# Pass 2 reworked: piecewise loads and normalisation, two activation spans per half, all message copies on ScalarE, a four-deep one-hot ring, reordered PE and DVE pair steps

A Trainium2 kernel in raw Bass, reviewed for correctness before it was run.

## The reference

~~~python
import numpy as np
import jax
import jax.numpy as jnp
def _softmax(x, axis=-1):
    return jax.nn.softmax(x, axis=axis)
def _gelu(x):
    return jax.nn.gelu(x, approximate=True)
def _silu(x):
    return jax.nn.silu(x)
def _sigmoid(x):
    return jax.nn.sigmoid(x)
def _layernorm(x, axis=-1, eps=1e-05):
    m = jnp.mean(x, axis=axis, keepdims=True)
    v = jnp.var(x, axis=axis, keepdims=True)
    return (x - m) / jnp.sqrt(v + eps)
def _scatter_add(tgt, idx, src, axis=0):
    return tgt.at[idx].add(src)
def _segment_sum(src, seg, n):
    return jax.ops.segment_sum(src, seg, n)
kernel_name = 'mk_gnn_resnorm_d1_gnn_r8_38a1e5'
def setup_inputs(seed: int=0):
    np.random.seed(seed)
    _w = jnp.asarray
    def _rec_inputs():
        import jax
        import jax.numpy as jnp
        _gk = jax.random.key(seed)
        x = -0.0005121 + 1.001 * jax.random.normal(jax.random.fold_in(_gk, 1), (12500, 64), jnp.float32)
        src = jax.random.randint(jax.random.fold_in(_gk, 2), (400000,), 0, 12500, jnp.int32)
        dst = jnp.minimum((12500 * jax.random.uniform(jax.random.fold_in(_gk, 3), (400000,)) ** 2.0).astype(jnp.int32), 99999)
        _o = jnp.argsort(dst, stable=True)
        src = src[_o]
        dst = dst[_o]
        edge_attr_64 = -8.16379e-05 + 0.999858 * jax.random.normal(jax.random.fold_in(_gk, 12), (400000, 64), jnp.float32)
        return (x, src, dst, edge_attr_64)
    x, src, dst, edge_attr_64 = _rec_inputs()
    def _L0_gnn_setup():
        import jax, jax.numpy as jnp
        import numpy as np
        BN_EPS = 1e-05
        def _batchnorm(x, gamma, beta):
            mean = jnp.mean(x, axis=0)
            var = jnp.mean(jnp.square(x - mean), axis=0)
            return (x - mean) * jax.lax.rsqrt(var + BN_EPS) * gamma + beta
        key = jax.random.key(seed)
        ks = jax.random.split(key, 6)
        N, E, D_atom, D_nbr = (6250, 200000, 64, 64)
        d_in, d_out = (2 * D_atom + D_nbr, 2 * D_atom)
        return {'atom_in_fea': jax.random.normal(ks[0], (N, D_atom), dtype=jnp.float32), 'nbr_fea': jax.random.normal(ks[1], (E, D_nbr), dtype=jnp.float32), 'edge_src': jax.random.randint(ks[2], (E,), 0, N), 'edge_dst': jax.random.randint(ks[3], (E,), 0, N), 'W': jax.random.normal(ks[4], (d_in, d_out), dtype=jnp.float32) * (1.0 / np.sqrt(d_in)), 'b': jax.random.normal(ks[5], (d_out,), dtype=jnp.float32) * 0.01, 'bn1_gamma': jnp.ones((d_out,), dtype=jnp.float32), 'bn1_beta': jnp.zeros((d_out,), dtype=jnp.float32), 'bn2_gamma': jnp.ones((D_atom,), dtype=jnp.float32), 'bn2_beta': jnp.zeros((D_atom,), dtype=jnp.float32)}
    _L0_gnn_all = _L0_gnn_setup()
    _L0_gnn_in = {k: v for k, v in _L0_gnn_all.items() if k in ('W', 'b', 'bn1_gamma', 'bn1_beta', 'bn2_gamma', 'bn2_beta')}
    del _L0_gnn_all
    return {'x': x, 'src': src, 'dst': dst, 'edge_attr_64': edge_attr_64, 'L0_gnn_W': _L0_gnn_in['W'], 'L0_gnn_b': _L0_gnn_in['b'], 'L0_gnn_bn1_gamma': _L0_gnn_in['bn1_gamma'], 'L0_gnn_bn1_beta': _L0_gnn_in['bn1_beta'], 'L0_gnn_bn2_gamma': _L0_gnn_in['bn2_gamma'], 'L0_gnn_bn2_beta': _L0_gnn_in['bn2_beta']}
def reference(x, src, dst, edge_attr_64, L0_gnn_W, L0_gnn_b, L0_gnn_bn1_gamma, L0_gnn_bn1_beta, L0_gnn_bn2_gamma, L0_gnn_bn2_beta):
    import jax
    import jax.numpy as jnp
    def _L0_gnn_ref(atom_in_fea, nbr_fea, edge_src, edge_dst, W, b, bn1_gamma, bn1_beta, bn2_gamma, bn2_beta):
        import jax, jax.numpy as jnp
        import numpy as np
        BN_EPS = 1e-05
        def _batchnorm(x, gamma, beta):
            mean = jnp.mean(x, axis=0)
            var = jnp.mean(jnp.square(x - mean), axis=0)
            return (x - mean) * jax.lax.rsqrt(var + BN_EPS) * gamma + beta
        N, D = atom_in_fea.shape
        total_fea = jnp.concatenate([atom_in_fea[edge_src], atom_in_fea[edge_dst], nbr_fea], axis=1)
        total_fea = _batchnorm(total_fea @ W + b, bn1_gamma, bn1_beta)
        filter_fea, core_fea = jnp.split(total_fea, 2, axis=1)
        nbr_msg = jax.nn.sigmoid(filter_fea) * jax.nn.softplus(core_fea)
        atom_update = jax.ops.segment_sum(nbr_msg, edge_dst, num_segments=N)
        atom_update = _batchnorm(atom_update, bn2_gamma, bn2_beta)
        return jax.nn.softplus(atom_in_fea + atom_update)
    x = _layernorm(x + _L0_gnn_ref(x, edge_attr_64, src, dst, L0_gnn_W, L0_gnn_b, L0_gnn_bn1_gamma, L0_gnn_bn1_beta, L0_gnn_bn2_gamma, L0_gnn_bn2_beta), axis=-1)
    return x
_drawn_inputs = setup_inputs
def setup_inputs(seed=0):
    import zlib
    import numpy as np
    out = dict(_drawn_inputs(seed))
    spreads = {'L0_gnn_bn1_gamma': (1.0, 0.6),
     'L0_gnn_bn1_beta': (0.0, 2.0),
     'L0_gnn_bn2_gamma': (1.0, 0.2),
     'L0_gnn_bn2_beta': (0.0, 0.1)}
    factors = {'edge_attr_64': 2.749, 'L0_gnn_b': 64.0}
    for name, (base, spread) in spreads.items():
        noise = np.random.default_rng([zlib.crc32(name.encode()), seed]).standard_normal(out[name].shape)
        drawn = base * np.exp(spread * noise) if base else spread * noise
        out[name] = jnp.asarray(drawn.astype(out[name].dtype))
    for name, factor in factors.items():
        out[name] = (out[name] * factor).astype(out[name].dtype)
    return out
~~~

## The kernel before

This version passed the check below.

Parts that the change does not touch are left out, as marked.

~~~python
from contextlib import ExitStack
import numpy as np
import concourse.bass as bass
from concourse import mybir
F32 = mybir.dt.float32
BF16 = mybir.dt.bfloat16
I32 = mybir.dt.int32
ALU = mybir.AluOpType
ACT = mybir.ActivationFunctionType
AX_X = mybir.AxisListType.X
P = 128
D = 64
Z = 2 * D
TILE = 128
TPC = 5
CH = TPC * TILE
HALF = CH // 2
BANK = 512
SLOTS = 5
WIN = 64
PARTS = 3
GROUP = 4
PPH = 6
EPS = 1e-5
EXP_LN_SET = "natural_log_exp_and_others"
SP_CAP = 30.0
def sizes(n_nodes, n_edges):
    chunks = n_edges // CH
    assert chunks * CH == n_edges and chunks % SLOTS == 0
    blocks = -(-n_nodes // P)
    groups = -(-(n_nodes - 1 + WIN) // (GROUP * P))
    groups += groups % 2
    pairs = -(-chunks // 2)
    return chunks, blocks, groups, pairs
def build_program(nc, a, out):
    n_nodes = a["x"].shape[0]
    n_edges = a["src_cols"].shape[1] * TILE
    chunks, blocks, groups, pairs = sizes(n_nodes, n_edges)
    tiles = chunks * TPC
    pair_tiles = 2 * pairs * TPC
    steps = chunks // SLOTS
    max_row = n_nodes - 1
    node_cols = max(blocks * P, n_nodes + WIN)
    idx_groups = -(-chunks // P)
    assert chunks % idx_groups == 0 and n_nodes % 2 == 0
    per_group = chunks // idx_groups
    table = nc.dram_tensor("dst_table", (groups * GROUP * P, PARTS * Z), BF16, kind="Internal").ap()
    z_gate = nc.dram_tensor("z_gate", (2 * pairs * D, CH), F32, kind="Internal").ap()
    z_core = nc.dram_tensor("z_core", (2 * pairs * D, CH), F32, kind="Internal").ap()
    keep = ExitStack()
    with keep:
        def sb_in(ctx, name, shape, dt=F32):
            return ctx.enter_context(nc.sbuf_tensor(name, shape, dt))
        def sem(name):
            return keep.enter_context(nc.semaphore(name))
# ... lines 56 to 58 left out
        dst_local = sb_in(keep, "dst_local", [P, pair_tiles])
        base_i = sb_in(keep, "base_i", [P, 2 * pairs], I32)
        unfit = sb_in(keep, "unfit", [1, 1], I32)
        affine = sb_in(keep, "affine", [P, 2])
# ... lines 63 to 65 left out
        nodes(nc, a, out, sem, keep, sb_in, locals())
    return nc
def pass1(nc, a, sem, keep, sb_in, g):
    chunks, groups, pairs, tiles, steps = g["chunks"], g["groups"], g["pairs"], g["tiles"], g["steps"]
    pair_tiles, max_row, idx_groups, per_group = g["pair_tiles"], g["max_row"], g["idx_groups"], g["per_group"]
    table, z_gate, z_core = g["table"], g["z_gate"], g["z_core"]
    ident, iota_row, dst_f, dst_local, base_i = g["ident"], g["iota_row"], g["dst_f"], g["dst_local"], g["base_i"]
    unfit, affine = g["unfit"], g["affine"]
    halves = 2 * chunks
    ctx = ExitStack()
    with ctx:
        def sb(name, shape, dt=F32):
            return sb_in(ctx, name, shape, dt)
        def ps(name, shape):
            return ctx.enter_context(nc.psum_tensor(name, shape, F32))
# ... lines 81 to 94 left out
        x_group = sb("x_group", [D, 2, GROUP * P])
        rest = sb("rest", [P, 2, GROUP * Z])
        parts = sb("parts", [P, 2, GROUP, PARTS, Z], BF16)
        src_idx = sb("src_idx", [P, SLOTS, TPC], I32)
# ... lines 99 to 102 left out
        x_dst_t = sb("x_dst_t", [D, CH])
        window = sb("window", [WIN, SLOTS, PARTS * Z], BF16)
        onehot_t = sb("onehot_t", [WIN, SLOTS, CH], BF16)
        z_out = sb("z_out", [P, SLOTS, CH])
        stats = sb("stats", [P, 6 * halves])
# ... lines 108 to 159 left out
        N_CONSTS = 9
# ... lines 161 to 163 left out
        def _(sp):
# ... lines 165 to 182 left out
            if 2 * pairs > chunks:
                sp.wait_ge(zero_made, 1)
                sp.dma_start(z_gate[chunks * D:, :], zero[:, :]).then_inc(pad_stored, 16)
                sp.dma_start(z_core[chunks * D:, :], zero[:, :]).then_inc(pad_stored, 16)
            for k in range(2):
                sp.wait_ge(table_stored[k], 16 * (groups // 2))
            sp.wait_ge(unfit_known, 1)
            def load_chunk(i, j, first):
                c = i * SLOTS + j
                if not first:
                    sp.wait_ge(z_done, c - SLOTS + 1)
                sp.dma_start(feats[D:P, j, :], a["edge_chunks"][bass.ds(c * D, D), :]).then_inc(edges_loaded[j], 16)
                row = sp.value_load(base_i[0:1, bass.ds(c, 1)], min_val=0, max_val=max_row)
                sp.dma_start(window[:, j, :], table[bass.ds(row, WIN), :]).then_inc(window_loaded[j], 16)
            with sp.If(flag(sp) < 1):
                for j in range(SLOTS):
# ... lines 199 to 202 left out
            with sp.Else():
                with sp.Fori(0, chunks) as c:
                    sp.wait_ge(any_idx, c + 1)
                    sp.dma_start(feats[D:P, 0, :], a["edge_chunks"][bass.ds(c * D, D), :]).then_inc(any_edges, 16)
                    sp.wait_ge(any_z_copied, c + 1)
                    sp.dma_start(z_gate[bass.ds(c * D, D), :], z_out[0:D, 0, :]).then_inc(any_stored, 16)
                    sp.dma_start(z_core[bass.ds(c * D, D), :], z_out[D:P, 0, :]).then_inc(any_stored, 16)
                sp.wait_ge(any_stored, 32 * chunks)
            if 2 * pairs > chunks:
                sp.wait_ge(pad_stored, 32)
        @block.gpsimd
        def _(pool):
            nc.gpsimd.memset(zero[:, :], 0.0).then_inc(zero_made, 1)
            pool.wait_ge(unfit_known, 1)
            def gather(rows, idx, done):
                pool.sem_inc(gathers_due, 1)
                for t in range(TPC):
                    pool.indirect_dma_start(
                        rows[:, t * D:(t + 1) * D], None, a["x"],
                        bass.IndirectOffsetOnAxis(ap=idx[:, t:t + 1], axis=0)).then_inc(done, 16)
            def gather_chunk(i, j, first):
                c = i * SLOTS + j
                pool.wait_ge(idx_copied, c + 1)
                if not first:
                    pool.wait_ge(xt_done, c - SLOTS + 1)
                gather(x_src[:, j, :], src_idx[:, j, :], src_gathered[j])
            with pool.If(flag(pool) < 1):
# ... lines 230 to 234 left out
            with pool.Else():
                with pool.Fori(0, chunks) as c:
                    pool.wait_ge(any_idx, c + 1)
                    gather(x_src[:, 0, :], src_idx[:, 0, :], any_gathered)
                    gather(x_dst[:, :], dst_idx[:, :], any_gathered)
            pool.wait_ge(affine_step, 3)
            nc.gpsimd.tensor_tensor(small[:, 2:3], small[:, 0:1], small[:, 1:2], ALU.pow).then_inc(affine_step, 1)
        @block.vector
        def _(dve):
            done = [0]
            def step(ins):
                done[0] += 1
                ins.then_inc(window_step, 1)
                dve.wait_ge(window_step, done[0])
            step(nc.vector.memset(dst_f[:, :], -1.0))
            step(nc.vector.memset(dst_local[:, :], -1.0))
# ... lines 251 to 324 left out
            with dve.Else():
                def any_chunk(c, first):
                    if not first:
                        dve.wait_ge(any_stats, c)
                    nc.vector.tensor_copy(src_idx[:, 0, :], src_all[:, bass.ds(c * TPC, TPC)])\
                        .then_inc(window_step, 1)
                    dve.wait_ge(window_step, done[0] + 1 + c)
                    nc.vector.tensor_copy(dst_idx[:, :], dst_i[:, bass.ds(c * TPC, TPC)]).then_inc(any_idx, 1)
                    dve.wait_ge(any_turned, c + 1)
                    nc.vector.tensor_copy(x_dst_t[:, :], dst_ps[0:D, 0:CH]).then_inc(any_dst_copied, 1)
# ... lines 335 to 344 left out
            dve.wait_ge(affine_step, 1)
            nc.vector.tensor_scalar(small[:, 0:1], moments[:, 1:2], EPS, None, ALU.add).then_inc(affine_step, 1)
            nc.vector.memset(small[:, 1:2], -0.5).then_inc(affine_step, 1)
            dve.wait_ge(affine_step, 4)
# ... lines 349 to 355 left out
        def _(pe):
# ... lines 357 to 421 left out
            with pe.If(flag(pe) < 1):
# ... lines 423 to 426 left out
                with pe.Fori(1, steps) as i:
                    for j in range(SLOTS):
                        prepare(i, j, False)
                        if j == 0:
                            form_z(i - 1, SLOTS - 1, False)
                        else:
                            form_z(i, j - 1, False)
                form_z(steps - 1, SLOTS - 1, False)
                pe.wait_ge(z_done, chunks)
            with pe.Else():
                with pe.Fori(0, chunks) as c:
# ... lines 438 to 443 left out
                    for h in range(2):
                        cols = slice(h * HALF, (h + 1) * HALF)
                        nc.tensor.matmul(z_halves[:, h, :], w_both[:, :], feats[:, 0, cols], start=True, stop=False)
                        last = nc.tensor.matmul(z_halves[:, h, :], w_dst[:, :], x_dst_t[:, cols],
# ... lines 448 to 451 left out
        def _(act):
            def table_group(i, k, first):
                n = 2 * i + k
                act.wait_ge(table_product, n + 1)
                if not first:
                    act.wait_ge(table_stored[k], 16 * i)
                nc.scalar.activation(parts[:, k, :, 0, :], pre_ps[:, k, :].rearrange("p (b z) -> p b z", z=Z),
                                     ACT.Copy).then_inc(part_hi, 1)
                act.wait_ge(part_rest, n + 1)
                nc.scalar.activation(parts[:, k, :, 1, :], rest[:, k, :].rearrange("p (b z) -> p b z", z=Z),
                                     ACT.Copy).then_inc(part_mid, 1)
                act.wait_ge(part_lo, n + 1)
                act.dma_start(table[bass.ds(n * GROUP * P, GROUP * P), :].rearrange("(b p) f -> p b f", p=P),
                              parts[:, k, :, :, :].rearrange("p b s z -> p b (s z)")).then_inc(table_stored[k], 16)
            for k in range(2):
# ... lines 467 to 472 left out
            def copy_features(i, j, first):
                c = i * SLOTS + j
                act.wait_ge(xt_done, c + 1)
                if not first:
                    act.wait_ge(z_done, c - SLOTS + 1)
                nc.scalar.activation(feats[0:D, j, :], xt_ps[0:D, 0:CH], ACT.Copy).then_inc(xt_copied, 1)
            def copy_z(i, j, first):
                c = i * SLOTS + j
                act.wait_ge(z_done, c + 1)
                if not first:
                    act.wait_ge(z_stored[j], 32 * i)
                    act.wait_ge(stats_done, c - SLOTS + 1)
                nc.scalar.activation(z_out[:, j, :].rearrange("p (h n) -> p h n", n=HALF), z_halves,
                                     ACT.Identity, bias=bias[:, 0:1]).then_inc(z_copied, 1)
                act.wait_ge(z_copied, c + 1)
                act.dma_start(z_gate[bass.ds(c * D, D), :], z_out[0:D, j, :]).then_inc(z_stored[j], 16)
                act.dma_start(z_core[bass.ds(c * D, D), :], z_out[D:P, j, :]).then_inc(z_stored[j], 16)
            with act.If(flag(act) < 1):
                copy_features(0, 0, True)
# ... lines 492 to 494 left out
                with act.Fori(1, steps) as i:
                    for j in range(SLOTS):
                        copy_features(i, j, False)
                        if j == 0:
                            copy_z(i - 1, SLOTS - 1, False)
                        else:
                            copy_z(i, j - 1, False)
                copy_z(steps - 1, SLOTS - 1, False)
                for j in range(SLOTS):
                    act.wait_ge(z_stored[j], 32 * steps)
            with act.Else():
                def any_chunk(c, first):
                    act.wait_ge(any_turned, c + 1)
                    nc.scalar.activation(feats[0:D, 0, :], xt_ps[0:D, 0:CH], ACT.Copy).then_inc(any_src_copied, 1)
                    act.wait_ge(any_z, c + 1)
                    if not first:
                        act.wait_ge(any_stored, 32 * c)
                    nc.scalar.activation(z_out[:, 0, :].rearrange("p (h n) -> p h n", n=HALF), z_halves,
# ... lines 513 to 517 left out
def pass2(nc, a, sem, keep, sb_in, g):
    pairs, blocks, max_row = g["pairs"], g["blocks"], g["max_row"]
    z_gate, z_core = g["z_gate"], g["z_core"]
    ident, iota_row, dst_f, dst_local, base_i = g["ident"], g["iota_row"], g["dst_f"], g["dst_local"], g["base_i"]
    unfit, affine, sums = g["unfit"], g["affine"], g["sums"]
    body = 2 * PPH
    loops = pairs // body
    left = pairs - loops * body
    assert loops >= 1 and left <= PPH
    ptiles = 2 * TPC
    RING = 3
    ctx = ExitStack()
    with ctx:
        def sb(name, shape, dt=F32):
            return sb_in(ctx, name, shape, dt)
        def ps(name, shape):
            return ctx.enter_context(nc.psum_tensor(name, shape, F32))
        gate = sb("gate", [P, 2, PPH * CH])
        core = sb("core", [P, 2, PPH * CH])
        soft = sb("soft", [P, 2, PPH * CH])
        message = sb("message", [P, RING, CH])
        onehot = sb("onehot", [P, RING, ptiles, WIN])
        gate_affine = sb("gate_affine", [P, 2])
        core_affine = sb("core_affine", [P, 2])
        any_local = sb("any_local", [P, TPC])
        turn_ps = ps("turn_ps", [P, RING, 2 * BANK])
        sum_ps = ps("sum_ps", [P, 2, BANK])
        affine_loaded = sem("affine_loaded")
        sums_zero = sem("sums_zero")
        gate_loaded = [sem(f"gate_loaded{s}") for s in range(2)]
        core_loaded = [sem(f"core_loaded{s}") for s in range(2)]
        sigmoid_done = sem("sigmoid_done")
        norms_due = sem("norms_due")
        normed = sem("normed")
        capped = sem("capped")
        exp_done = sem("exp_done")
        log_done = sem("log_done")
        softplus_done = sem("softplus_done")
        product_done = sem("product_done")
        turned = sem("turned")
        copied_by_dve = sem("copied_by_dve")
        copied_by_act = sem("copied_by_act")
        onehot_made = sem("onehot_made")
        summed = sem("summed")
        sums_added = sem("sums_added")
        any_pair = sem("any_pair")
        any_local_made = sem("any_local_made")
        any_onehot = sem("any_onehot")
        any_summed = sem("any_summed")
        any_added = sem("any_added")
        DVE_COPIES = [0, 3]
        ACT_COPIES = [p for p in range(PPH) if p not in DVE_COPIES]
        def copied(half, p):
            own, mine = (copied_by_dve, DVE_COPIES) if p in DVE_COPIES else (copied_by_act, ACT_COPIES)
            return own, half * len(mine) + mine.index(p) + 1
        def place(i, k):
            return 2 * i + k // PPH, k % PPH
        block = ctx.enter_context(nc.Block())
        def flag(eng):
            return eng.value_load(unfit[0:1, 0:1], min_val=0, max_val=1)
        @block.sync
        def _(sp):
            for h in range(2):
                rows = slice(h * D, (h + 1) * D)
                sp.dma_start(gate_affine[rows, :], affine[0:D, :]).then_inc(affine_loaded, 16)
                sp.dma_start(core_affine[rows, :], affine[D:P, :]).then_inc(affine_loaded, 16)
            def load_half(i, s, n, first):
                half = 2 * i + s
                if not first:
                    sp.wait_ge(product_done, (half - 1) * PPH)
                for buf, z, done in ((gate, z_gate, gate_loaded), (core, z_core, core_loaded)):
                    sp.dma_start(buf[:, s, 0:n * CH].rearrange("p (k n) -> p k n", n=CH),
                                 z[bass.ds(half * PPH * P, n * P), :].rearrange("(k p) n -> p k n", p=P))\
                        .then_inc(done[s], 16)
            with sp.If(flag(sp) < 1):
                for s in range(2):
                    load_half(0, s, PPH, True)
                with sp.Fori(1, loops) as i:
                    for s in range(2):
                        load_half(i, s, PPH, False)
                if left:
                    load_half(loops, 0, left, False)
                sp.wait_ge(product_done, pairs)
            with sp.Else():
                def any_load(u, first):
                    if not first:
                        sp.wait_ge(any_pair, u)
                    sp.dma_start(gate[:, 0, 0:CH], z_gate[bass.ds(u * P, P), :]).then_inc(gate_loaded[0], 16)
                    sp.dma_start(core[:, 0, 0:CH], z_core[bass.ds(u * P, P), :]).then_inc(core_loaded[0], 16)
                any_load(0, True)
                with sp.Fori(1, pairs) as u:
                    any_load(u, False)
                sp.wait_ge(any_pair, pairs)
            sp.wait_ge(affine_loaded, 64)
        @block.gpsimd
        def _(pool):
            pool.wait_ge(affine_loaded, 64)
            def norm(s, n):
                cols = slice(0, n * CH)
                pool.sem_inc(norms_due, 1)
                nc.gpsimd.tensor_scalar(core[:, s, cols], core[:, s, cols], core_affine[:, 0:1],
                                        core_affine[:, 1:2], ALU.mult, ALU.add).then_inc(normed, 1)
            def cap(s, n, half):
                cols = slice(0, n * CH)
                pool.wait_ge(normed, half + 1)
                pool.sem_inc(norms_due, 1)
                nc.gpsimd.tensor_scalar(soft[:, s, cols], core[:, s, cols], SP_CAP, None, ALU.min)\
                    .then_inc(capped, 1)
            def norm_half(i, s, n, first):
                half = 2 * i + s
                pool.wait_ge(core_loaded[s], 16 * (i + 1))
                norm(s, n)
                if not first:
                    pool.wait_ge(turned, (half - 1) * PPH)
                cap(s, n, half)
            with pool.If(flag(pool) < 1):
                for s in range(2):
                    norm_half(0, s, PPH, True)
                with pool.Fori(1, loops) as i:
                    for s in range(2):
                        norm_half(i, s, PPH, False)
                if left:
                    norm_half(loops, 0, left, False)
            with pool.Else():
                with pool.Fori(0, pairs) as u:
                    pool.wait_ge(core_loaded[0], 16 * (u + 1))
                    norm(0, 1)
                    cap(0, 1, u)
            pool.wait_ge(sums_zero, 1)
        @block.scalar
        def _(act):
            act.wait_ge(affine_loaded, 64)
            def gates(s, n):
                cols = slice(0, n * CH)
                nc.scalar.activation(gate[:, s, cols], gate[:, s, cols], ACT.Sigmoid,
                                     bias=gate_affine[:, 1:2], scale=gate_affine[:, 0:1]).then_inc(sigmoid_done, 1)
            def exps(s, n, half):
                cols = slice(0, n * CH)
                nc.scalar.preload_act_table_set(EXP_LN_SET)
                act.wait_ge(capped, half + 1)
                nc.scalar.activation(soft[:, s, cols], soft[:, s, cols], ACT.Exp).then_inc(exp_done, 1)
            def logs(s, n, half):
                cols = slice(0, n * CH)
                act.wait_ge(exp_done, half + 1)
                nc.scalar.activation(soft[:, s, cols], soft[:, s, cols], ACT.Ln, bias=1.0).then_inc(log_done, 1)
            def copy_message(i, k, first):
                u = i * body + k
                half, p = place(i, k)
                act.wait_ge(turned, u + 1)
                if not first:
                    act.wait_ge(summed, u - RING + 1)
                nc.scalar.activation(message[:, k % RING, :], turn_ps[:, k % RING, 0:CH], ACT.Copy)\
                    .then_inc(copied_by_act, 1)
            def half(i, s, n, first):
                number = 2 * i + s
                before = [] if first and s == 0 else [(s - 1) * PPH + p for p in ACT_COPIES]
                act.wait_ge(gate_loaded[s], 16 * (i + 1))
                gates(s, n)
                for k in before[0:1]:
                    copy_message(i, k, first and k < RING)
                exps(s, n, number)
                for k in before[1:2]:
                    copy_message(i, k, first and k < RING)
                logs(s, n, number)
                for k in before[2:]:
                    copy_message(i, k, first and k < RING)
            with act.If(flag(act) < 1):
                for s in range(2):
                    half(0, s, PPH, True)
                with act.Fori(1, loops) as i:
                    for s in range(2):
                        half(i, s, PPH, False)
                if left:
                    half(loops, 0, left, False)
                rest = [p - PPH for p in ACT_COPIES] if not left else [p for p in ACT_COPIES if p < left]
                for k in rest:
                    copy_message(loops, k, False)
                act.wait_ge(log_done, 2 * loops + (left > 0))
            with act.Else():
                with act.Fori(0, pairs) as u:
                    act.wait_ge(gate_loaded[0], 16 * (u + 1))
                    gates(0, 1)
                    exps(0, 1, u)
                    logs(0, 1, u)
                act.wait_ge(log_done, pairs)
        @block.vector
        def _(dve):
            nc.vector.memset(sums[:, :], 0.0).then_inc(sums_zero, 1)
            dve.wait_ge(sums_zero, 1)
            iota_many = iota_row[:, 0:WIN].unsqueeze(1).broadcast_to([P, ptiles, WIN])
            def mark(u, k, first):
                if not first:
                    dve.wait_ge(summed, u - RING + 1)
                nc.vector.tensor_tensor(
                    onehot[:, k % RING, :, :], iota_many,
                    dst_local[:, bass.ds(u * ptiles, ptiles)].unsqueeze(2).broadcast_to([P, ptiles, WIN]),
                    ALU.is_equal).then_inc(onehot_made, 1)
            def combine(s, p, u, half):
                cols = slice(p * CH, (p + 1) * CH)
                dve.wait_ge(log_done, half + 1)
                nc.vector.tensor_tensor(soft[:, s, cols], soft[:, s, cols], core[:, s, cols], ALU.max)\
                    .then_inc(softplus_done, 1)
                dve.wait_ge(softplus_done, u + 1)
                dve.wait_ge(sigmoid_done, half + 1)
                nc.vector.tensor_tensor(soft[:, s, cols], soft[:, s, cols], gate[:, s, cols], ALU.mult)\
                    .then_inc(product_done, 1)
            def copy_message(u, r, first):
                dve.wait_ge(turned, u + 1)
                if not first:
                    dve.wait_ge(summed, u - RING + 1)
                nc.vector.tensor_copy(message[:, r, :], turn_ps[:, r, 0:CH]).then_inc(copied_by_dve, 1)
            def add_sums(u, r, first):
                dve.wait_ge(summed, u + 1)
                for h in range(2):
                    rows = slice(h * D, (h + 1) * D)
                    node = dve.value_load(base_i[0:1, bass.ds(2 * u + h, 1)], min_val=0, max_val=max_row)
                    if not first:
                        dve.wait_ge(sums_added, 2 * u + h - 1)
                    nc.vector.tensor_tensor(sums[rows, bass.ds(node, WIN)], sums[rows, bass.ds(node, WIN)],
                                            sum_ps[rows, r, 0:WIN], ALU.add).then_inc(sums_added, 1)
            def pair(i, k, first):
                u = i * body + k
                half, p = place(i, k)
                mark(u, k, first and k < RING)
                combine(k // PPH, p, u, half)
                if not (first and k < 1) and (k - 1) % PPH in DVE_COPIES:
                    copy_message(u - 1, (k - 1) % RING, first and k - 1 < RING)
                if not (first and k < 3):
                    add_sums(u - 3, (k - 3) % 2, first and k == 3)
            with dve.If(flag(dve) < 1):
                for k in range(body):
                    pair(0, k, True)
                with dve.Fori(1, loops) as i:
                    for k in range(body):
                        pair(i, k, False)
                for k in range(left):
                    pair(loops, k, False)
                if (left - 1) % PPH in DVE_COPIES:
                    copy_message(pairs - 1, (pairs - 1) % RING, False)
                for u in range(pairs - 3, pairs):
                    add_sums(u, u % 2, False)
                dve.wait_ge(sums_added, 2 * pairs)
            with dve.Else():
                by_block = onehot[:, 0, :, :].rearrange("p t w -> p (t w)").rearrange("p (t w) -> p t w", w=P)
                def any_window(u, h, w):
                    n = (2 * u + h) * blocks + w
                    rows = slice(h * D, (h + 1) * D)
                    dve.wait_ge(any_local_made, n + 2 * u + h + 1)
                    nc.vector.tensor_tensor(
# ... lines 767 to 769 left out
                    dve.wait_ge(any_onehot, n + 1)
                    nc.vector.tensor_scalar(any_local[:, :], any_local[:, :], float(P), None, ALU.subtract)\
                        .then_inc(any_local_made, 1)
                    dve.wait_ge(any_summed, n + 1)
                    nc.vector.tensor_tensor(sums[rows, bass.ds(w * P, P)], sums[rows, bass.ds(w * P, P)],
                                            sum_ps[rows, 0, 0:P], ALU.add).then_inc(any_added, 1)
                with dve.Fori(0, pairs) as u:
                    combine(0, 0, u, u)
                    dve.wait_ge(turned, u + 1)
                    nc.vector.tensor_copy(message[:, 0, :], turn_ps[:, 0, 0:CH]).then_inc(copied_by_dve, 1)
                    for h in range(2):
                        if h:
                            dve.wait_ge(any_local_made, (2 * u + h) * (blocks + 1))
                        nc.vector.tensor_copy(any_local[:, :], dst_f[:, bass.ds((2 * u + h) * TPC, TPC)])\
                            .then_inc(any_local_made, 1)
                        with dve.Fori(0, blocks) as w:
# ... lines 786 to 791 left out
        def _(pe):
            def turn(s, p, r):
                for t in range(TPC):
                    at = p * CH + t * TILE
                    last = nc.tensor.transpose(turn_ps[:, r, t * P:(t + 1) * P], soft[:, s, at:at + TILE],
                                               ident[:, :])
                last.then_inc(turned, 1)
            def turn_pair(i, k, first):
                pe.wait_ge(product_done, i * body + k + 1)
                if not first:
                    pe.wait_ge(*copied(*place(i, k - RING)))
                turn(k // PPH, k % PPH, k % RING)
            def sum_pair(i, k, first):
                u = i * body + k
                pe.wait_ge(*copied(*place(i, k)))
                pe.wait_ge(onehot_made, u + 1)
                if not first:
                    pe.wait_ge(sums_added, 2 * u - 2)
                for h in range(2):
                    for t in range(TPC):
                        last = nc.tensor.matmul(sum_ps[h * D:(h + 1) * D, k % 2, 0:WIN],
                                                message[:, k % RING, t * P + h * D:t * P + (h + 1) * D],
                                                onehot[:, k % RING, h * TPC + t, :],
                                                start=t == 0, stop=t == TPC - 1)
                last.then_inc(summed, 1)
            def pair(i, k, first):
                turn_pair(i, k, first and k < RING)
                if not (first and k < 2):
                    sum_pair(i, k - 2, first and k < 4)
            with pe.If(flag(pe) < 1):
                for k in range(body):
                    pair(0, k, True)
                with pe.Fori(1, loops) as i:
                    for k in range(body):
                        pair(i, k, False)
                for k in range(left):
                    pair(loops, k, False)
                for k in range(left - 2, left):
                    sum_pair(loops, k, False)
                pe.wait_ge(summed, pairs)
            with pe.Else():
                with pe.Fori(0, pairs) as u:
                    pe.wait_ge(product_done, u + 1)
                    turn(0, 0, 0)
                    for h in range(2):
                        with pe.Fori(0, blocks) as w:
                            pe.wait_ge(copied_by_dve, u + 1)
                            pe.wait_ge(any_onehot, (2 * u + h) * blocks + w + 1)
                            for t in range(TPC):
                                last = nc.tensor.matmul(sum_ps[h * D:(h + 1) * D, 0, 0:P],
                                                        message[:, 0, t * P + h * D:t * P + (h + 1) * D],
                                                        onehot[:, 0, 2 * t:2 * t + 2, :].rearrange("p a w -> p (a w)"),
                                                        start=t == 0, stop=t == TPC - 1)
                            last.then_inc(any_summed, 1)
                pe.wait_ge(any_summed, 2 * pairs * blocks)
def nodes(nc, a, out, sem, keep, sb_in, g):
    n_nodes = a["x"].shape[0]
    half = n_nodes // 2
    sums = g["sums"]
    pieces = [(at, min(BANK, half - at)) for at in range(0, half, BANK)]
    n = len(pieces)
    ctx = ExitStack()
    with ctx:
        def sb(name, shape, dt=F32):
            return sb_in(ctx, name, shape, dt)
        def ps(name, shape):
            return ctx.enter_context(nc.psum_tensor(name, shape, F32))
# ... lines 859 to 883 left out
        scaled = sem("scaled")
        capped = sem("node_capped")
        exp_done = sem("node_exp_done")
        log_done = sem("node_log_done")
        softplus_done = sem("node_softplus_done")
        total_done = sem("total_done")
# ... lines 890 to 898 left out
        def cols(k):
            at, width = pieces[k]
            return slice(at, at + width)
        def width(k):
            return slice(0, pieces[k][1])
        @block.sync
        def _(sp):
# ... lines 906 to 911 left out
        @block.gpsimd
        def _(pool):
            pool.wait_ge(stats2_step, n + 8)
            nc.gpsimd.tensor_tensor(small2[:, 4:5], small2[:, 2:3], small2[:, 3:4], ALU.pow).then_inc(power_done, 1)
            for k in range(n):
                pool.wait_ge(softplus_done, k + 1)
                nc.gpsimd.tensor_tensor(total[:, cols(k)], work[:, cols(k)], x_half[:, cols(k)], ALU.add)\
                    .then_inc(total_done, 1)
        @block.scalar
        def _(act):
# ... lines 922 to 926 left out
            for k in range(n):
                act.wait_ge(folded, k + 1)
                nc.scalar.activation(update[:, cols(k)], node_ps[:, k % 2, width(k)], ACT.Copy).then_inc(fold_copied, 1)
            nc.scalar.preload_act_table_set(EXP_LN_SET)
            act.wait_ge(eps_set, 1)
            def softplus(k):
                act.wait_ge(capped, k + 1)
                nc.scalar.activation(work[:, cols(k)], work[:, cols(k)], ACT.Exp).then_inc(exp_done, 1)
                act.wait_ge(exp_done, k + 1)
                nc.scalar.activation(work[:, cols(k)], work[:, cols(k)], ACT.Ln, bias=1.0).then_inc(log_done, 1)
            def square(k):
                act.wait_ge(centered, k + 1)
# ... lines 939 to 981 left out
        def _(dve):
# ... lines 983 to 987 left out
            def step(ins):
                done[0] += 1
                ins.then_inc(stats2_step, 1)
                dve.wait_ge(stats2_step, done[0])
            dve.wait_ge(stats2_step, n)
            step(nc.vector.bn_aggr(moments2[:, :], stats2[:, :]))
# ... lines 994 to 1008 left out
            def node_update(k):
# ... lines 1010 to 1012 left out
                nc.vector.tensor_scalar(work[:, cols(k)], update[:, cols(k)], offset, SP_CAP, ALU.add, ALU.min)\
                    .then_inc(capped, 1)
            def softplus(k):
                dve.wait_ge(log_done, k + 1)
                nc.vector.scalar_tensor_tensor(out=work[:, cols(k)], in0=update[:, cols(k)], scalar=offset,
                                               in1=work[:, cols(k)], op0=ALU.add, op1=ALU.max)\
# ... lines 1019 to 1037 left out
def kernel(**inputs):
# ... lines 1039 to 1049 left out
    arrays = {
# ... lines 1051 to 1062 left out
        "iota_row": np.tile(iota, (P, 1)),
        "iota_col": iota.reshape(P, 1).copy(),
        "fold": np.tile(np.eye(D, dtype=np.float32), (2, 1)),
        "fold_wide": np.tile(np.eye(D, dtype=np.float32), (2, 2)),
# ... lines 1067 to 1070 left out
    aps = {name: nc.dram_tensor(f"in_{name}", v.shape, mybir.dt.from_np(v.dtype), kind="ExternalInput").ap()
           for name, v in arrays.items()}
    out = nc.dram_tensor("out", (P, n_nodes // 2), F32, kind="ExternalOutput").ap()
# ... lines 1074 to 1077 left out
~~~

## The change

The second pass should overlap its engines better. Each half of six pairs is loaded, normalised and capped in pieces of two pairs, so DMA and GpSimd refill a buffer as soon as its old pairs are consumed. ScalarE runs sigmoid, exp and log over a four-pair span and a two-pair span, with one message copy from the previous half after each activation, which takes the copies off VectorE and leaves one counter `message_copied`. VectorE loads window starts early, combines before marking, and gets a fourth one-hot slot, while TensorE sums pair u-2 before it turns pair u.

~~~diff
--- before.py
+++ after.py
@@ -20,8 +20,9 @@
 WIN = 64
 PARTS = 3
 GROUP = 4
 PPH = 6
+PIECE = 2
 EPS = 1e-5
 EXP_LN_SET = "natural_log_exp_and_others"
 SP_CAP = 30.0
 def sizes(n_nodes, n_edges):
@@ -525,8 +526,9 @@
     left = pairs - loops * body
     assert loops >= 1 and left <= PPH
     ptiles = 2 * TPC
     RING = 3
+    HOTS = 4
     ctx = ExitStack()
     with ctx:
         def sb(name, shape, dt=F32):
             return sb_in(ctx, name, shape, dt)
@@ -535,18 +537,18 @@
         gate = sb("gate", [P, 2, PPH * CH])
         core = sb("core", [P, 2, PPH * CH])
         soft = sb("soft", [P, 2, PPH * CH])
         message = sb("message", [P, RING, CH])
-        onehot = sb("onehot", [P, RING, ptiles, WIN])
+        onehot = sb("onehot", [P, HOTS, ptiles, WIN])
         gate_affine = sb("gate_affine", [P, 2])
         core_affine = sb("core_affine", [P, 2])
         any_local = sb("any_local", [P, TPC])
         turn_ps = ps("turn_ps", [P, RING, 2 * BANK])
         sum_ps = ps("sum_ps", [P, 2, BANK])
         affine_loaded = sem("affine_loaded")
         sums_zero = sem("sums_zero")
-        gate_loaded = [sem(f"gate_loaded{s}") for s in range(2)]
-        core_loaded = [sem(f"core_loaded{s}") for s in range(2)]
+        gate_loaded = [[sem(f"gate_loaded{s}_{q}") for q in range(PPH // PIECE)] for s in range(2)]
+        core_loaded = [[sem(f"core_loaded{s}_{q}") for q in range(PPH // PIECE)] for s in range(2)]
         sigmoid_done = sem("sigmoid_done")
         norms_due = sem("norms_due")
         normed = sem("normed")
         capped = sem("capped")
@@ -554,23 +556,21 @@
         log_done = sem("log_done")
         softplus_done = sem("softplus_done")
         product_done = sem("product_done")
         turned = sem("turned")
-        copied_by_dve = sem("copied_by_dve")
-        copied_by_act = sem("copied_by_act")
+        message_copied = sem("message_copied")
         onehot_made = sem("onehot_made")
         summed = sem("summed")
         sums_added = sem("sums_added")
         any_pair = sem("any_pair")
         any_local_made = sem("any_local_made")
         any_onehot = sem("any_onehot")
         any_summed = sem("any_summed")
         any_added = sem("any_added")
-        DVE_COPIES = [0, 3]
-        ACT_COPIES = [p for p in range(PPH) if p not in DVE_COPIES]
-        def copied(half, p):
-            own, mine = (copied_by_dve, DVE_COPIES) if p in DVE_COPIES else (copied_by_act, ACT_COPIES)
-            return own, half * len(mine) + mine.index(p) + 1
+        def pieces(n):
+            return [(q, min(PIECE, n - q * PIECE)) for q in range(-(-n // PIECE))]
+        def spans(n):
+            return [(lo, min(hi, n)) for lo, hi in ((0, 2 * PIECE), (2 * PIECE, PPH)) if lo < n]
         def place(i, k):
             return 2 * i + k // PPH, k % PPH
         block = ctx.enter_context(nc.Block())
         def flag(eng):
@@ -582,14 +582,15 @@
                 sp.dma_start(gate_affine[rows, :], affine[0:D, :]).then_inc(affine_loaded, 16)
                 sp.dma_start(core_affine[rows, :], affine[D:P, :]).then_inc(affine_loaded, 16)
             def load_half(i, s, n, first):
                 half = 2 * i + s
-                if not first:
-                    sp.wait_ge(product_done, (half - 1) * PPH)
-                for buf, z, done in ((gate, z_gate, gate_loaded), (core, z_core, core_loaded)):
-                    sp.dma_start(buf[:, s, 0:n * CH].rearrange("p (k n) -> p k n", n=CH),
-                                 z[bass.ds(half * PPH * P, n * P), :].rearrange("(k p) n -> p k n", p=P))\
-                        .then_inc(done[s], 16)
+                for q, m in pieces(n):
+                    if not first:
+                        sp.wait_ge(product_done, (half - 2) * PPH + (q + 1) * PIECE)
+                    for buf, z, done in ((core, z_core, core_loaded), (gate, z_gate, gate_loaded)):
+                        sp.dma_start(buf[:, s, q * PIECE * CH:(q * PIECE + m) * CH].rearrange("p (k n) -> p k n", n=CH),
+                                     z[bass.ds((half * PPH + q * PIECE) * P, m * P), :]
+                                     .rearrange("(k p) n -> p k n", p=P)).then_inc(done[s][q], 16)
             with sp.If(flag(sp) < 1):
                 for s in range(2):
                     load_half(0, s, PPH, True)
                 with sp.Fori(1, loops) as i:
@@ -601,36 +602,37 @@
             with sp.Else():
                 def any_load(u, first):
                     if not first:
                         sp.wait_ge(any_pair, u)
-                    sp.dma_start(gate[:, 0, 0:CH], z_gate[bass.ds(u * P, P), :]).then_inc(gate_loaded[0], 16)
-                    sp.dma_start(core[:, 0, 0:CH], z_core[bass.ds(u * P, P), :]).then_inc(core_loaded[0], 16)
+                    sp.dma_start(gate[:, 0, 0:CH], z_gate[bass.ds(u * P, P), :]).then_inc(gate_loaded[0][0], 16)
+                    sp.dma_start(core[:, 0, 0:CH], z_core[bass.ds(u * P, P), :]).then_inc(core_loaded[0][0], 16)
                 any_load(0, True)
                 with sp.Fori(1, pairs) as u:
                     any_load(u, False)
                 sp.wait_ge(any_pair, pairs)
             sp.wait_ge(affine_loaded, 64)
         @block.gpsimd
         def _(pool):
             pool.wait_ge(affine_loaded, 64)
-            def norm(s, n):
-                cols = slice(0, n * CH)
+            def norm(s, first_pair, n):
+                cols = slice(first_pair * CH, (first_pair + n) * CH)
                 pool.sem_inc(norms_due, 1)
                 nc.gpsimd.tensor_scalar(core[:, s, cols], core[:, s, cols], core_affine[:, 0:1],
                                         core_affine[:, 1:2], ALU.mult, ALU.add).then_inc(normed, 1)
-            def cap(s, n, half):
-                cols = slice(0, n * CH)
-                pool.wait_ge(normed, half + 1)
+            def cap(s, first_pair, n, number):
+                cols = slice(first_pair * CH, (first_pair + n) * CH)
+                pool.wait_ge(normed, number + 1)
                 pool.sem_inc(norms_due, 1)
                 nc.gpsimd.tensor_scalar(soft[:, s, cols], core[:, s, cols], SP_CAP, None, ALU.min)\
                     .then_inc(capped, 1)
             def norm_half(i, s, n, first):
                 half = 2 * i + s
-                pool.wait_ge(core_loaded[s], 16 * (i + 1))
-                norm(s, n)
-                if not first:
-                    pool.wait_ge(turned, (half - 1) * PPH)
-                cap(s, n, half)
+                for q, m in pieces(n):
+                    pool.wait_ge(core_loaded[s][q], 16 * (i + 1))
+                    norm(s, q * PIECE, m)
+                    if not first:
+                        pool.wait_ge(turned, (half - 2) * PPH + (q + 1) * PIECE)
+                    cap(s, q * PIECE, m, half * (PPH // PIECE) + q)
             with pool.If(flag(pool) < 1):
                 for s in range(2):
                     norm_half(0, s, PPH, True)
                 with pool.Fori(1, loops) as i:
@@ -639,48 +641,54 @@
                 if left:
                     norm_half(loops, 0, left, False)
             with pool.Else():
                 with pool.Fori(0, pairs) as u:
-                    pool.wait_ge(core_loaded[0], 16 * (u + 1))
-                    norm(0, 1)
-                    cap(0, 1, u)
+                    pool.wait_ge(core_loaded[0][0], 16 * (u + 1))
+                    norm(0, 0, 1)
+                    cap(0, 0, 1, u)
             pool.wait_ge(sums_zero, 1)
         @block.scalar
         def _(act):
             act.wait_ge(affine_loaded, 64)
-            def gates(s, n):
-                cols = slice(0, n * CH)
+            def gates(s, lo, hi):
+                cols = slice(lo * CH, hi * CH)
                 nc.scalar.activation(gate[:, s, cols], gate[:, s, cols], ACT.Sigmoid,
                                      bias=gate_affine[:, 1:2], scale=gate_affine[:, 0:1]).then_inc(sigmoid_done, 1)
-            def exps(s, n, half):
-                cols = slice(0, n * CH)
-                nc.scalar.preload_act_table_set(EXP_LN_SET)
-                act.wait_ge(capped, half + 1)
+            def exps(s, lo, hi):
+                cols = slice(lo * CH, hi * CH)
                 nc.scalar.activation(soft[:, s, cols], soft[:, s, cols], ACT.Exp).then_inc(exp_done, 1)
-            def logs(s, n, half):
-                cols = slice(0, n * CH)
-                act.wait_ge(exp_done, half + 1)
+            def logs(s, lo, hi, number):
+                cols = slice(lo * CH, hi * CH)
+                act.wait_ge(exp_done, number + 1)
                 nc.scalar.activation(soft[:, s, cols], soft[:, s, cols], ACT.Ln, bias=1.0).then_inc(log_done, 1)
             def copy_message(i, k, first):
                 u = i * body + k
-                half, p = place(i, k)
                 act.wait_ge(turned, u + 1)
                 if not first:
                     act.wait_ge(summed, u - RING + 1)
                 nc.scalar.activation(message[:, k % RING, :], turn_ps[:, k % RING, 0:CH], ACT.Copy)\
-                    .then_inc(copied_by_act, 1)
+                    .then_inc(message_copied, 1)
             def half(i, s, n, first):
                 number = 2 * i + s
-                before = [] if first and s == 0 else [(s - 1) * PPH + p for p in ACT_COPIES]
-                act.wait_ge(gate_loaded[s], 16 * (i + 1))
-                gates(s, n)
-                for k in before[0:1]:
-                    copy_message(i, k, first and k < RING)
-                exps(s, n, number)
-                for k in before[1:2]:
-                    copy_message(i, k, first and k < RING)
-                logs(s, n, number)
-                for k in before[2:]:
+                copies = iter([] if first and s == 0 else range((s - 1) * PPH, s * PPH))
+                def copy_one():
+                    for k in copies:
+                        copy_message(i, k, first and k < RING)
+                        break
+                for lo, hi in spans(n):
+                    for q in range(lo // PIECE, -(-hi // PIECE)):
+                        act.wait_ge(gate_loaded[s][q], 16 * (i + 1))
+                    gates(s, lo, hi)
+                    copy_one()
+                nc.scalar.preload_act_table_set(EXP_LN_SET)
+                for lo, hi in spans(n):
+                    act.wait_ge(capped, number * (PPH // PIECE) + -(-hi // PIECE))
+                    exps(s, lo, hi)
+                    copy_one()
+                for at, (lo, hi) in enumerate(spans(n)):
+                    logs(s, lo, hi, 2 * number + at)
+                    copy_one()
+                for k in copies:
                     copy_message(i, k, first and k < RING)
             with act.If(flag(act) < 1):
                 for s in range(2):
                     half(0, s, PPH, True)
@@ -688,75 +696,70 @@
                     for s in range(2):
                         half(i, s, PPH, False)
                 if left:
                     half(loops, 0, left, False)
-                rest = [p - PPH for p in ACT_COPIES] if not left else [p for p in ACT_COPIES if p < left]
-                for k in rest:
+                for k in range(left) if left else range(-PPH, 0):
                     copy_message(loops, k, False)
-                act.wait_ge(log_done, 2 * loops + (left > 0))
+                act.wait_ge(log_done, 4 * loops + len(spans(left)))
             with act.Else():
                 with act.Fori(0, pairs) as u:
-                    act.wait_ge(gate_loaded[0], 16 * (u + 1))
-                    gates(0, 1)
-                    exps(0, 1, u)
-                    logs(0, 1, u)
+                    act.wait_ge(gate_loaded[0][0], 16 * (u + 1))
+                    gates(0, 0, 1)
+                    nc.scalar.preload_act_table_set(EXP_LN_SET)
+                    act.wait_ge(capped, u + 1)
+                    exps(0, 0, 1)
+                    logs(0, 0, 1, u)
                 act.wait_ge(log_done, pairs)
         @block.vector
         def _(dve):
             nc.vector.memset(sums[:, :], 0.0).then_inc(sums_zero, 1)
             dve.wait_ge(sums_zero, 1)
             iota_many = iota_row[:, 0:WIN].unsqueeze(1).broadcast_to([P, ptiles, WIN])
             def mark(u, k, first):
                 if not first:
-                    dve.wait_ge(summed, u - RING + 1)
+                    dve.wait_ge(summed, u - HOTS + 1)
                 nc.vector.tensor_tensor(
-                    onehot[:, k % RING, :, :], iota_many,
+                    onehot[:, k % HOTS, :, :], iota_many,
                     dst_local[:, bass.ds(u * ptiles, ptiles)].unsqueeze(2).broadcast_to([P, ptiles, WIN]),
                     ALU.is_equal).then_inc(onehot_made, 1)
-            def combine(s, p, u, half):
+            def combine(s, p, u, span):
                 cols = slice(p * CH, (p + 1) * CH)
-                dve.wait_ge(log_done, half + 1)
+                dve.wait_ge(log_done, span + 1)
                 nc.vector.tensor_tensor(soft[:, s, cols], soft[:, s, cols], core[:, s, cols], ALU.max)\
                     .then_inc(softplus_done, 1)
                 dve.wait_ge(softplus_done, u + 1)
-                dve.wait_ge(sigmoid_done, half + 1)
+                dve.wait_ge(sigmoid_done, span + 1)
                 nc.vector.tensor_tensor(soft[:, s, cols], soft[:, s, cols], gate[:, s, cols], ALU.mult)\
                     .then_inc(product_done, 1)
-            def copy_message(u, r, first):
-                dve.wait_ge(turned, u + 1)
-                if not first:
-                    dve.wait_ge(summed, u - RING + 1)
-                nc.vector.tensor_copy(message[:, r, :], turn_ps[:, r, 0:CH]).then_inc(copied_by_dve, 1)
-            def add_sums(u, r, first):
+            def window_starts(u):
+                return [dve.value_load(base_i[0:1, bass.ds(2 * u + h, 1)], min_val=0, max_val=max_row)
+                        for h in range(2)]
+            def add_sums(u, r, starts, first):
                 dve.wait_ge(summed, u + 1)
-                for h in range(2):
+                for h, node in enumerate(starts):
                     rows = slice(h * D, (h + 1) * D)
-                    node = dve.value_load(base_i[0:1, bass.ds(2 * u + h, 1)], min_val=0, max_val=max_row)
                     if not first:
                         dve.wait_ge(sums_added, 2 * u + h - 1)
                     nc.vector.tensor_tensor(sums[rows, bass.ds(node, WIN)], sums[rows, bass.ds(node, WIN)],
                                             sum_ps[rows, r, 0:WIN], ALU.add).then_inc(sums_added, 1)
             def pair(i, k, first):
                 u = i * body + k
                 half, p = place(i, k)
-                mark(u, k, first and k < RING)
-                combine(k // PPH, p, u, half)
-                if not (first and k < 1) and (k - 1) % PPH in DVE_COPIES:
-                    copy_message(u - 1, (k - 1) % RING, first and k - 1 < RING)
-                if not (first and k < 3):
-                    add_sums(u - 3, (k - 3) % 2, first and k == 3)
+                starts = None if first and k < 3 else window_starts(u - 3)
+                combine(k // PPH, p, u, 2 * half + p // (2 * PIECE))
+                mark(u, k, first and k < HOTS)
+                if starts:
+                    add_sums(u - 3, (k - 3) % 2, starts, first and k == 3)
             with dve.If(flag(dve) < 1):
                 for k in range(body):
                     pair(0, k, True)
                 with dve.Fori(1, loops) as i:
                     for k in range(body):
                         pair(i, k, False)
                 for k in range(left):
                     pair(loops, k, False)
-                if (left - 1) % PPH in DVE_COPIES:
-                    copy_message(pairs - 1, (pairs - 1) % RING, False)
                 for u in range(pairs - 3, pairs):
-                    add_sums(u, u % 2, False)
+                    add_sums(u, u % 2, window_starts(u), False)
                 dve.wait_ge(sums_added, 2 * pairs)
             with dve.Else():
                 by_block = onehot[:, 0, :, :].rearrange("p t w -> p (t w)").rearrange("p (t w) -> p t w", w=P)
                 def any_window(u, h, w):
@@ -775,9 +778,9 @@
                                             sum_ps[rows, 0, 0:P], ALU.add).then_inc(any_added, 1)
                 with dve.Fori(0, pairs) as u:
                     combine(0, 0, u, u)
                     dve.wait_ge(turned, u + 1)
-                    nc.vector.tensor_copy(message[:, 0, :], turn_ps[:, 0, 0:CH]).then_inc(copied_by_dve, 1)
+                    nc.vector.tensor_copy(message[:, 0, :], turn_ps[:, 0, 0:CH]).then_inc(message_copied, 1)
                     for h in range(2):
                         if h:
                             dve.wait_ge(any_local_made, (2 * u + h) * (blocks + 1))
                         nc.vector.tensor_copy(any_local[:, :], dst_f[:, bass.ds((2 * u + h) * TPC, TPC)])\
@@ -798,27 +801,27 @@
                 last.then_inc(turned, 1)
             def turn_pair(i, k, first):
                 pe.wait_ge(product_done, i * body + k + 1)
                 if not first:
-                    pe.wait_ge(*copied(*place(i, k - RING)))
+                    pe.wait_ge(message_copied, i * body + k - RING + 1)
                 turn(k // PPH, k % PPH, k % RING)
             def sum_pair(i, k, first):
                 u = i * body + k
-                pe.wait_ge(*copied(*place(i, k)))
+                pe.wait_ge(message_copied, u + 1)
                 pe.wait_ge(onehot_made, u + 1)
                 if not first:
                     pe.wait_ge(sums_added, 2 * u - 2)
                 for h in range(2):
                     for t in range(TPC):
                         last = nc.tensor.matmul(sum_ps[h * D:(h + 1) * D, k % 2, 0:WIN],
                                                 message[:, k % RING, t * P + h * D:t * P + (h + 1) * D],
-                                                onehot[:, k % RING, h * TPC + t, :],
+                                                onehot[:, k % HOTS, h * TPC + t, :],
                                                 start=t == 0, stop=t == TPC - 1)
                 last.then_inc(summed, 1)
             def pair(i, k, first):
-                turn_pair(i, k, first and k < RING)
                 if not (first and k < 2):
                     sum_pair(i, k - 2, first and k < 4)
+                turn_pair(i, k, first and k < RING)
             with pe.If(flag(pe) < 1):
                 for k in range(body):
                     pair(0, k, True)
                 with pe.Fori(1, loops) as i:
@@ -834,9 +837,9 @@
                     pe.wait_ge(product_done, u + 1)
                     turn(0, 0, 0)
                     for h in range(2):
                         with pe.Fori(0, blocks) as w:
-                            pe.wait_ge(copied_by_dve, u + 1)
+                            pe.wait_ge(message_copied, u + 1)
                             pe.wait_ge(any_onehot, (2 * u + h) * blocks + w + 1)
                             for t in range(TPC):
                                 last = nc.tensor.matmul(sum_ps[h * D:(h + 1) * D, 0, 0:P],
                                                         message[:, 0, t * P + h * D:t * P + (h + 1) * D],
~~~

## The check

The check is the build for the chip, then a run in the instruction-level simulator with its race detector on. The run must end, and the outputs must be finite and agree with the reference within bounds. The ways it can end:

A. it passes
B. a data race: two accesses to the same memory (SBUF, PSUM or DRAM) that nothing orders, a PSUM bank conflict among them
C. a semaphore race: a wait that different increments can meet, or an increment or clear that is not ordered with a wait and can change what the wait sees
D. deadlock or hang: instructions wait on each other for ever, whether the build finds the cycle, the simulator stops, or the run times out
E. NaN or inf turns up in an output or on the way
F. wrong values: finite, but they differ from the reference by more than the check allows
G. a read of memory that was never written or still holds another tile's data, or an access out of bounds
H. the build refuses the kernel: no space, an operand or instruction that the hardware rules do not allow, or a check of the builder such as low-precision accumulation
I. the chip stops the program with an error

## The review, before the run

Sizes: chunks = 625, pairs = 313, body = 12, loops = 26, left = 1. The fitting path handles halves 0 to 51 in full and half 52 with one pair. For a full half, `pieces(6)` gives three pieces and `spans(6)` gives (0,4),(4,6). For the last half they give one piece and one span (0,1).

**gate and core refill.** SP waits `product_done >= (half - 2) * PPH + (q + 1) * PIECE`. That means every pair through piece q of the previous user of the slot has been multiplied. The product follows the max that reads `core`, and it waits for `sigmoid_done` and `log_done`. So the ACT, GpSimd and DVE accesses to that piece are all finished. Half 52 waits for 302, which covers pairs 300 and 301. Each `[s][q]` semaphore has one DMA in flight, and the next is issued only after a chain that includes the wait on the previous value. No wait can be met by a mixture of DMAs.

**soft refill.** `cap` waits `turned >= (half - 2) * PPH + (q + 1) * PIECE`, so PE has read those pairs. Span 0 holds exactly pieces 0 and 1, and a product in it needs the whole span's log. A cap therefore cannot meet an older Exp or Ln on the same columns.

**Counters.**
- `normed` and `capped` advance 3 per full half. ACT waits `3*number + 2`, then `+ 3`. Half 52 waits for 157, and 52*3+1 = 157 are made.
- `sigmoid_done`, `exp_done` and `log_done` advance 2 per half. DVE uses `2 * half + p // (2 * PIECE)`, so p = 0..3 and 4..5 split as the spans do. The last is 105, which equals `4 * loops + len(spans(left))`.
- `copies` is an iterator, so the `for … break` in `copy_one` resumes. Six calls per full half after half 0 make six copies. Half 52 makes three, then drains three, and the tail copies u = 312. The total is 313, in ascending order.

**Rings.**
- `message` has 3 slots. ACT waits `summed >= u - 2`, which is pair u-3.
- `turn_ps` has 3 slots of two banks. PE waits `message_copied >= u - 2`.
- `onehot` has 4 slots. `mark` waits `summed >= u - 3`. Both writer and reader index `k % HOTS`, and 12 is divisible by 4, so negative k also maps to the right slot.
- `sum_ps` has 2 slots. PE waits `sums_added >= 2u - 2`, which is pair u-2 in both row halves.
- These two tensors take 6 + 2 PSUM banks, and concurrent accesses fall in different banks.

**Deadlock, the least trusted place.** PE now requires copy u-2 before it turns u, and ACT holds each half's copies until the next half.
- In half h, copy (h-1, p) needs turn (h-1, p). That needs sum (h-1, p-2), whose copy ACT issued earlier.
- It also needs the DVE combine of (h-1, p), whose logs were finished in the previous ACT half.
- DVE pair u-1 must first finish `add_sums(u-4)`. PE sums that pair in step u-2.
- `capped` for half h needs turns only from half h-2, and ACT has already copied all of those.
- Tail: sum(311) needs 620 additions, reached with pair 309. sum(312) needs 622, reached with pair 310. The order closes.

**DVE.** `window_starts` keeps two loaded values live across the combine and mark. The number of value loads is unchanged, and `base_i` comes from pass 1. The `sums` chain keeps its wait `2 * u + h - 1` per row half.

**General path.** One norm, cap, sigmoid, exp and log per pair match `u + 1`. `message_copied` is raised there by DVE only, and by ACT only in the other branch.

**Space and shapes.** The extra one-hot slot adds 2560 bytes per partition. The visible pass 2 total is about 189 KB, below the usable 208 KiB that the Trainium skill's SBUF page gives. About seven more semaphores are taken; the hidden declarations leave a small doubt. The largest DRAM row end is 40064, the tensor's size.

**Numerics.** The arithmetic is unchanged; only the column grouping and the copying engine differ.

Chances: A 91%, B 2%, C 1%, D 2%, E 0.5%, F 1%, G 0.5%, H 2%, I 0%.

Forecast: A

## The result

The version passed the check.

## Why

With 400,000 edges and 640 per chunk there are 625 chunks, 313 pairs, 26 full double halves and one pair left. The counts below use these numbers.

**Counters.** Exp for a span waits `act.wait_ge(capped, number * (PPH // PIECE) + -(-hi // PIECE))`. That is 3·number+2, then 3·number+3, and GpSimd makes three caps per full half. The last half waits for 157, and 157 are made. Waiting for one piece only would let Exp read columns that the second cap still writes.

VectorE maps a pair to its span by `2 * half + p // (2 * PIECE)`: pairs 0 to 3 to the first span, 4 and 5 to the second. Dividing by `PIECE` alone would ask for the wrong log.

**Refills.** After the first use of a slot each piece waits `sp.wait_ge(product_done, (half - 2) * PPH + (q + 1) * PIECE)`, so every earlier user of those columns has finished. `cap` waits for the matching `turned`. Each piece has its own load semaphore. One semaphore shared by three pieces in flight could reach a multiple of 16 by mixed completions, the case that the Trainium skill's page "DMA: Bandwidth & Descriptors" warns of.

**One-hot ring.** Writer and reader both use `k % HOTS`, the wait is `summed, u - HOTS + 1`, and 12 is a multiple of 4, so negative `k` finds the same slot. Leaving `k % RING` in the matmul would have read another pair's marks.

**One copy counter.** All copies on the fitting path come from ScalarE in ascending order. `copies` is an iterator, so `copy_one` resumes where it stopped: six calls in a full half, three calls and three drained in the last, then pair 312.

**Progress.** In code order ScalarE runs half h-1, with the copies of half h-2, and then half h. In half h it waits for caps, caps wait for turns of half h-2, and those turns are already done, since ScalarE waited for each of them before its copy in half h-1.

Within a half, turn u follows sum u-2. That sum needs copy u-2 and `sums_added` of 2u-6. VectorE reaches 2u-6 in pair u-1, whose logs are finished before ScalarE copies pair u. At the tail, sum 311 needs 620 additions, reached when VectorE adds pair 309 in its pair 312, and sum 312 needs 622, reached with pair 310.

Moving the copies of half h-2 after the Exp of half h would close a cycle (not run). ScalarE would wait for a cap, the cap for turn 3 of half h-2, and that turn for copy 0, which stands later on ScalarE.

**Not settled.** For the changed kernel only one result is shown, a pass, with no timing and no run with a part left out. For these inputs 64 adjacent nodes at the thinnest end hold about 1,024 edges, so a 640-edge chunk should fit its window and the `Else` branches were probably not run. The lines that set `unfit` are left out, so this rests on arithmetic.

## On a chip

The pass does not show that the hoped-for overlap appears: the Trainium skill's page "SBUF — State Buffer" says a VectorE instruction with two SBUF inputs contends with a GpSimd instruction that reads SBUF, and `combine` runs beside `norm` and `cap`. Final accuracy on a chip is also open. No chip run is shown.

## The review in hindsight

The forecast was right. The step that decided it was the walk over the pipeline between ScalarE, TensorE and VectorE: `capped` for half h needs turns only from half h-2, "and ACT has already copied all of those". Together with the exact totals 157, 105 and 313, this closed places where a change of granularity can leave a wait one unit off.

One gap is real. For a middle half the review gave sum (h-1, p-2) only its copy as a condition. TensorE also waits `pe.wait_ge(sums_added, 2 * u - 2)` there, and VectorE serves that wait of sum u in its pair u+1. Its ring list names the wait, but its deadlock walk worked it out only for the tail, although it named `add_sums(u-4)` as part of VectorE pair u-1. That is the same addition, and it lies early enough, so the conclusion stands.

The general path was closed by counts and by which engine raises `message_copied`. The review did not say that these inputs probably never enter it.

## What to carry to other kernels

When a counter changes its unit, from halves to pieces or spans, rewrite every wait as a number for a first, a middle and a last partial trip, and compare it with the increments made. When work is deferred to a later stage on one engine, list all the waits of each instruction it feeds, slot releases included, and check that the instruction which meets each wait can run before the waiting one. When a ring changes depth, check the index on both sides, the wait distance, and that the loop body is a multiple of the new depth. Give each DMA in flight that is waited for separately its own semaphore.
